# A change to a kernel

A Trainium2 kernel in Tile for eight cores. Each change is traced through the code before it is run; then its result is given, and at the end why.

## The inputs

From the reference program:

~~~python
kernel_name = 'mk_seq_preln_d1_jaxref_r4_b929b8'
~~~

The reference program's inputs, by name, type and shape, before any split over the cores:

~~~text
L0_attn_x: bfloat16 [4, 2048, 256]
L0_attn_W_in: bfloat16 [1024, 256]
L0_attn_conv_w: bfloat16 [512, 1, 4]
L0_attn_conv_b: bfloat16 [512]
L0_attn_W_x: bfloat16 [33, 512]
L0_attn_W_dt: bfloat16 [512, 1]
L0_attn_b_dt: bfloat16 [512]
L0_attn_A_log: bfloat16 [16]
L0_attn_D: bfloat16 [512]
L0_attn_W_out: bfloat16 [256, 512]
L0_ffn_w1_w: bfloat16 [1024, 256]
L0_ffn_w1_s: bfloat16 [1024]
L0_ffn_w2_w: bfloat16 [1024, 256]
L0_ffn_w2_s: bfloat16 [1024]
L0_ffn_h1_w: bfloat16 [1024, 1024]
L0_ffn_h1_s: bfloat16 [1024]
L0_ffn_h2_w: bfloat16 [1024, 1024]
L0_ffn_h2_s: bfloat16 [1024]
L0_ffn_w3_w: bfloat16 [256, 1024]
L0_ffn_w3_s: bfloat16 [256]
~~~

## The kernel

This version passes the check below. Lines that stand in the diff are not repeated here, as marked.

~~~python
import concourse.bass as bass
import concourse.tile as tile
from concourse import mybir
from concourse.masks import make_identity
BF = mybir.dt.bfloat16
# ... lines 6 to 16 stand in the diff
        "L0_ffn_w1_w": (eight, None),
        "L0_ffn_w1_s": (eight,),
        "L0_ffn_w2_w": (eight, None),
        "L0_ffn_w2_s": (eight,),
        "L0_ffn_h1_w": (eight, None),
        "L0_ffn_h1_s": (eight,),
        "L0_ffn_h2_w": (eight, None),
        "L0_ffn_h2_s": (eight,),
        "L0_ffn_w3_w": (eight, None),
        "L0_ffn_w3_s": (eight,),
        "L0_attn_W_out": (eight, None),
        "L0_attn_W_dt": ("hbm", None),
        "L0_attn_b_dt": ("hbm",),
        "L0_attn_D": ("hbm",),
    }
def kernel(tc, ins, outs):
    nc = tc.nc
    out = outs[0]
    x = ins["L0_attn_x"]
    pid = nc.partition_id()
    half = pid % 2
    batch = pid // 2
    with (
# ... lines 40 to 52 stand in the diff
        oth = 256 - half * 256
        for i, off in enumerate((own, oth, 512 + half * 256)):
            nc.sync.dma_start(
                out=wn[:, 2 * i : 2 * i + 2, :],
                in_=w_in[bass.ds(off, 256), :].rearrange("(k p) c -> p k c", p=128),
            )
        wx = cp.tile([33, 4, 128], BF, name="wx")
# ... lines 60 to 96 stand in the diff
            nc.tensor.transpose(pt[:, j, :33], wx[:, j, :], ident[:33, :33])
        nc.vector.tensor_copy(wxT[:], pt[:, :, :33])
        cwf = cp.tile([128, 4, 4], F32, name="cwf")
        nc.vector.tensor_copy(cwf[:], cw[:])
        cbf = cp.tile([128, 4], F32, name="cbf")
        nc.vector.tensor_copy(cbf[:], cb[:])
        bdtf = cp.tile([128, 2], F32, name="bdtf")
        nc.vector.tensor_copy(bdtf[:], bdt[:])
        dskf = cp.tile([128, 2], F32, name="dskf")
        nc.vector.tensor_copy(dskf[:], dsk[:])
# ... lines 107 to 365 stand in the diff
~~~

## The check

Each version is built for the chip and then run in the instruction-level simulator with its race detector on. The run must end, and the outputs must be finite and agree with the reference within bounds. A version can fail by a data race, a semaphore race, a deadlock, NaN or inf, wrong values, a read of memory that it has not written, or a refusal by the build. The simulator fills memory that was never written with NaN and refuses most reads of bytes that still belong to an earlier tile. Tile gives a tile its slot at its first write; tiles of one tag take their slots in the order in which the code first writes them, while other ready work may be reordered; a deadlock over slots is found when the kernel is built. The race detector takes semaphore waits and drains, with what follows from them, as order. Queue order serves between TensorE's matmuls and transposes, except in the row-tile case below; on another engine it does not order a compute instruction's write after an earlier compute instruction's read, whatever the distance. It also counts as data races, when nothing orders them, two engines on one PSUM bank and 32-partition quadrant, reads included; two matmuls from different row tiles of one tiling mode into one bank and quadrant; and two Pool instructions in which different Q7 cores both read or both write the same 16 partitions, the cores being counted from each operand's start partition. A wait on an engine's compute instruction covers its earlier compute instructions. Most reads of SBUF or PSUM bytes last written under another tensor's name are refused, padding included.

## Change 1, to the kernel above

~~~diff
--- before.py
+++ after.py
@@ -6,11 +6,11 @@
 F32 = mybir.dt.float32
 ALU = mybir.AluOpType
 ACTF = mybir.ActivationFunctionType
+ENG = mybir.EngineType
 CORES = [list(range(8))]
-SEQ = 2048
-T = 512
-NCH = SEQ // T
-TS = T // 8
+CHUNKS = (256, 512, 512, 512, 256)
+TM = max(CHUNKS)
+STARTS = tuple(sum(CHUNKS[:i]) for i in range(len(CHUNKS)))
 def input_shard_spec():
     eight = ("core_a", "core_b", "hbm")
     return {
@@ -40,13 +40,24 @@
         tc.sbuf_pool(name="const", bufs=1) as cp,
         tc.sbuf_pool(name="work", bufs=2) as wp,
         tc.sbuf_pool(name="scan", bufs=2) as sp,
-        tc.psum_pool(name="pmisc", bufs=3) as pm,
+        tc.psum_pool(name="pmisc", bufs=5) as pm,
         tc.psum_pool(name="py", bufs=1) as py,
-        tc.psum_pool(name="pf", bufs=3) as pf,
         tc.tile_pool(name="dram", bufs=2, space=bass.MemoryType.DRAM) as dp,
     ):
+        xts = {}
+        def load_x(c):
+            T, t0 = CHUNKS[c], STARTS[c]
+            xt = wp.tile([128, TM // 128, 256], BF, name="xt", tag="xt")
+            nc.sync.dma_start(
+                out=xt[:, : T // 128, :],
+                in_=x[bass.ds(batch, 1), t0 : t0 + T, :].rearrange("o (j p) d -> p (o j) d", p=128),
+            )
+            xts[c] = xt
+        load_x(0)
         ident = cp.tile([128, 128], BF, name="ident")
         make_identity(nc, ident[:])
+        mhalf = cp.tile([128, 4], F32, name="mhalf")
+        nc.vector.memset(mhalf[:], -0.5)
         wn = cp.tile([128, 6, 256], BF, name="wn")
         w_in = ins["L0_attn_W_in"]
         own = half * 256
@@ -60,37 +71,37 @@
         cw = cp.tile([128, 4, 4], BF, name="cw")
         cb = cp.tile([128, 4], BF, name="cb")
         for i, off in enumerate((own, oth)):
-            nc.sync.dma_start(
-                out=wx[:, 2 * i : 2 * i + 2, :],
-                in_=ins["L0_attn_W_x"][:, bass.ds(off, 256)].rearrange("r (k p) -> r k p", p=128),
-            )
-            nc.scalar.dma_start(
+            nc.gpsimd.dma_start(
                 out=cw[:, 2 * i : 2 * i + 2, :],
                 in_=ins["L0_attn_conv_w"][bass.ds(off, 256), :, :].rearrange("(k p) o t -> p k (o t)", p=128),
             )
             nc.scalar.dma_start(
+                out=wx[:, 2 * i : 2 * i + 2, :],
+                in_=ins["L0_attn_W_x"][:, bass.ds(off, 256)].rearrange("r (k p) -> r k p", p=128),
+            )
+            nc.gpsimd.dma_start(
                 out=cb[:, 2 * i : 2 * i + 2],
                 in_=ins["L0_attn_conv_b"][bass.ds(off, 256)].rearrange("(k p) -> p k", p=128),
             )
-        bdt = cp.tile([128, 2], BF, name="bdt")
-        nc.scalar.dma_start(out=bdt[:], in_=ins["L0_attn_b_dt"][:].rearrange("(k p) -> p k", p=128))
-        dsk = cp.tile([128, 2], BF, name="dsk")
-        nc.scalar.dma_start(out=dsk[:], in_=ins["L0_attn_D"][:].rearrange("(k p) -> p k", p=128))
         wdt = cp.tile([33, 256], BF, name="wdt")
         nc.vector.memset(wdt[:], 0.0)
         nc.scalar.dma_start(out=wdt[32:33, :], in_=ins["L0_attn_W_dt"][:, :].rearrange("e o -> o e"))
+        bdt = cp.tile([128, 2], BF, name="bdt")
+        nc.scalar.dma_start(out=bdt[:], in_=ins["L0_attn_b_dt"][:].rearrange("(k p) -> p k", p=128))
         alog = cp.tile([128, 16], BF, name="alog")
         nc.scalar.dma_start(out=alog[:], in_=ins["L0_attn_A_log"][:].unsqueeze(0).to_broadcast([128, 16]))
+        dsk = cp.tile([128, 2], BF, name="dsk")
+        nc.gpsimd.dma_start(out=dsk[:], in_=ins["L0_attn_D"][:].rearrange("(k p) -> p k", p=128))
         aneg = cp.tile([128, 16], F32, name="aneg")
         nc.scalar.activation(aneg[:], alog[:], ACTF.Exp)
         nc.vector.tensor_scalar_mul(aneg[:], aneg[:], -1.0)
         winT = cp.tile([128, 2, 6, 128], BF, name="winT")
-        for k in range(2):
-            for g in range(2):
+        for g in range(2):
+            for k in range(2):
                 pt = pm.tile([128, 3, 128], BF, name="pt", tag="m")
                 for j in range(3):
                     nc.tensor.transpose(pt[:, j, :], wn[:, 3 * g + j, 128 * k : 128 * k + 128], ident[:])
-                nc.vector.tensor_copy(winT[:, k, 3 * g : 3 * g + 3, :], pt[:])
+                nc.scalar.copy(winT[:, k, 3 * g : 3 * g + 3, :], pt[:])
         wxT = cp.tile([128, 4, 33], BF, name="wxT")
         pt = pm.tile([128, 4, 64], BF, name="pt", tag="m")
         for j in range(4):
@@ -107,259 +118,497 @@
         cdiag = cp.tile([128, 4, 4, 128], BF, name="cdiag")
         for e in range(4):
             for k in range(4):
-                nc.gpsimd.tensor_scalar_mul(cdiag[:, e, k, :], ident[:], cwf[:, e, k : k + 1])
+                nc.vector.tensor_scalar_mul(cdiag[:, e, k, :], ident[:], cwf[:, e, k : k + 1])
         ddiag = cp.tile([128, 2, 128], BF, name="ddiag")
         for e in range(2):
-            nc.gpsimd.tensor_scalar_mul(ddiag[:, e, :], ident[:], dskf[:, e : e + 1])
+            nc.vector.tensor_scalar_mul(ddiag[:, e, :], ident[:], dskf[:, e : e + 1])
+        state = cp.tile([128, 2, 16], F32, name="state")
+        nc.vector.memset(state[:], 0.0)
         NW1, NH, NW3, NWO = 256, 1024, 256, 128
         o_w1, o_w2, o_wo = 0, NW1, 2 * NW1
         o_h1 = 2 * NW1 + NWO
         o_h2 = o_h1 + NH
         o_w3 = o_h2 + NH
         NTOT = o_w3 + NW3
-        wmine = wp.tile([128, NTOT], BF, name="wmine", tag="oall", bufs=1)
         wall = cp.tile([128, 8, NTOT], BF, name="wall")
-        for nm, sn, rows, cols, off in (
-            ("w1_w", "w1_s", 128, 256, o_w1),
-            ("w2_w", "w2_s", 128, 256, o_w2),
-            ("W_out", None, 32, 512, o_wo),
-            ("h1_w", "h1_s", 128, 1024, o_h1),
-            ("h2_w", "h2_s", 128, 1024, o_h2),
-            ("w3_w", "w3_s", 32, 1024, o_w3),
-        ):
-            pre = "L0_ffn_" if sn else "L0_attn_"
-            wnat = wp.tile([128, 1024], BF, name="wnat", tag="wnat")
-            nc.sync.dma_start(out=wnat[:rows, :cols], in_=ins[pre + nm][:, :])
-            if sn:
-                sc = wp.tile([128, 1], BF, name="sc", tag="sc")
-                nc.scalar.dma_start(out=sc[:rows, :], in_=ins[pre + sn][:].unsqueeze(1))
-                scf = wp.tile([128, 1], F32, name="scf", tag="scf")
-                nc.vector.tensor_copy(scf[:rows, :], sc[:rows, :])
-                nc.vector.tensor_scalar_mul(wnat[:rows, :cols], wnat[:rows, :cols], scf[:rows, :])
-            nb = cols // 128
-            for b0 in range(0, nb, 4):
-                n = min(4, nb - b0)
-                pt = pm.tile([128, n, rows], BF, name="pt", tag="m")
+        def weights():
+            wmine = wp.tile([128, NTOT], BF, name="wmine", tag="oall", bufs=1)
+            loads = []
+            for q, (nm, sn, rows, cols, off) in enumerate(
+                (
+                    ("w1_w", "w1_s", 128, 256, o_w1),
+                    ("w2_w", "w2_s", 128, 256, o_w2),
+                    ("W_out", None, 32, 512, o_wo),
+                    ("h1_w", "h1_s", 128, 1024, o_h1),
+                    ("h2_w", "h2_s", 128, 1024, o_h2),
+                    ("w3_w", "w3_s", 32, 1024, o_w3),
+                )
+            ):
+                pre = "L0_ffn_" if sn else "L0_attn_"
+                wnat = wp.tile([128, 1024], BF, name="wnat", tag=f"wnat{q % 3}", bufs=1)
+                nc.sync.dma_start(out=wnat[:rows, :cols], in_=ins[pre + nm][:, :])
+                sc = None
+                if sn:
+                    sc = wp.tile([128, 1], BF, name="sc", tag="sc", bufs=5)
+                    nc.sync.dma_start(out=sc[:rows, :], in_=ins[pre + sn][:].unsqueeze(1))
+                loads.append((wnat, sc, rows, cols, off))
+                if q == 2 or q == 5:
+                    yield
+                    for wnat, sc, rows, cols, off in loads:
+                        if sc is not None:
+                            scf = wp.tile([128, 1], F32, name="scf", tag="scf")
+                            nc.vector.tensor_copy(scf[:rows, :], sc[:rows, :])
+                            nc.vector.tensor_scalar_mul(wnat[:rows, :cols], wnat[:rows, :cols], scf[:rows, :])
+                        nb = cols // 128
+                        pt = pm.tile([128, nb, rows], BF, name="pt", tag="m")
+                        for j in range(nb):
+                            nc.tensor.transpose(
+                                pt[:, j, :], wnat[:rows, 128 * j : 128 * j + 128], ident[:rows, :rows]
+                            )
+                        nc.scalar.copy(
+                            wmine[:, off : off + nb * rows].rearrange("p (j r) -> p j r", r=rows), pt[:]
+                        )
+                        yield
+                    loads = []
+            with tc.collective(replica_groups=CORES, shared_outs=[wall[:]], sems=1) as cc:
+                (recv,) = cc.sems
+                cc.remote_dma_broadcast_einops(wall[:], wmine[:], remote_sem=recv, repeat="R p f -> S p R f")
+                cc.wait_inc(recv, 16, acquire=[wall[:]])
+        def ln_stats(src):
+            n = len(src)
+            st = wp.tile([128, 4, 6], F32, name="lnst", tag="lnst")
+            mv = wp.tile([128, 4, 2], F32, name="lnmv", tag="lnmv")
+            rs = wp.tile([128, 4, 1], F32, name="lnrs", tag="lnrs")
+            p = src[0].shape[0]
+            for j in range(n):
+                nc.vector.bn_stats(st[:p, j, :], src[j])
+            for j in range(n):
+                nc.vector.bn_aggr(mv[:p, j, :], st[:p, j, :])
+            nc.vector.tensor_scalar_add(rs[:p, :n, :], mv[:p, :n, 1:2], 1e-5)
+            nc.gpsimd.tensor_tensor(rs[:p, :n, :], rs[:p, :n, :], mhalf[:p, :n].unsqueeze(2), ALU.pow)
+            return mv, rs
+        def ln_norm(src, dst, st):
+            mv, rs = st
+            p = src[0].shape[0]
+            for j in range(len(src)):
+                nc.vector.tensor_scalar(dst[j], src[j], mv[:p, j, 0:1], rs[:p, j, :], ALU.subtract, ALU.mult)
+        halo = cp.tile([128, 4, 4], BF, name="halo")
+        class A:
+            def __init__(self, c):
+                self.c, self.T = c, CHUNKS[c]
+            def stats(self):
+                n = self.T // 128
+                xt = xts.pop(self.c)
+                self.src = [xt[:, j, :] for j in range(n)]
+                self.st = ln_stats(self.src)
+            def norm(self):
+                T, n = self.T, self.T // 128
+                xn = wp.tile([128, TM // 128, 256], BF, name="xn", tag="xn", bufs=1)
+                ln_norm(self.src, [xn[:, j, :] for j in range(n)], self.st)
+                self.xnT = wp.tile([128, 2, TM], BF, name="xnT", tag="xnT")
+                pt = pm.tile([128, 2, TM], BF, name="pt", tag="m")
                 for j in range(n):
-                    nc.tensor.transpose(
-                        pt[:, j, :], wnat[:rows, 128 * (b0 + j) : 128 * (b0 + j) + 128], ident[:rows, :rows]
-                    )
-                nc.any.tensor_copy(
-                    wmine[:, off + b0 * rows : off + (b0 + n) * rows].rearrange("p (j r) -> p j r", r=rows), pt[:]
-                )
-        with tc.collective(replica_groups=CORES, shared_outs=[wall[:]], sems=1) as cc:
-            (recv,) = cc.sems
-            cc.remote_dma_broadcast_einops(wall[:], wmine[:], remote_sem=recv, repeat="R p f -> S p R f")
-            cc.wait_inc(recv, 16, acquire=[wall[:]])
-        xres = cp.tile([128, NCH, 2, 256], BF, name="xres")
-        for c in range(NCH):
-            for b in range(4):
-                nc.scalar.dma_start(
-                    out=xres[64 * (b % 2) : 64 * (b % 2) + 64, c, b // 2, :],
-                    in_=x[b, bass.ds(c * T + pid * TS, TS), :],
-                )
-        state = cp.tile([128, 2, 16], F32, name="state")
-        nc.vector.memset(state[:], 0.0)
-        mhalf = cp.tile([128, 4], F32, name="mhalf")
-        nc.vector.memset(mhalf[:], -0.5)
-        def layernorm(src, dst, n):
-            st = wp.tile([128, n, 6], F32, name="lnst", tag=f"lnst{n}")
-            mv = wp.tile([128, n, 2], F32, name="lnmv", tag=f"lnmv{n}")
-            rs = wp.tile([128, n, 1], F32, name="lnrs", tag=f"lnrs{n}")
-            for j in range(n):
-                nc.vector.bn_stats(st[:, j, :], src[j])
-                nc.vector.bn_aggr(mv[:, j, :], st[:, j, :])
-            nc.vector.tensor_scalar_add(rs[:], mv[:, :, 1:2], 1e-5)
-            nc.gpsimd.tensor_tensor(rs[:], rs[:], mhalf[:, :n].unsqueeze(2), ALU.pow)
-            for j in range(n):
-                nc.vector.tensor_scalar(dst[j], src[j], mv[:, j, 0:1], rs[:, j, :], ALU.subtract, ALU.mult)
-        prev_xpad = [None]
-        def stage_a(c):
-            xt = wp.tile([128, 4, 256], BF, name="xt", tag="xt")
-            nc.sync.dma_start(
-                out=xt[:],
-                in_=x[bass.ds(batch, 1), c * T : (c + 1) * T, :].rearrange("o (j p) d -> p (o j) d", p=128),
-            )
-            xn = wp.tile([128, 4, 256], BF, name="xn", tag="xn")
-            layernorm([xt[:, j, :] for j in range(4)], [xn[:, j, :] for j in range(4)], 4)
-            xnT = wp.tile([128, 2, T], BF, name="xnT", tag="xnT")
-            pt = pm.tile([128, 2, T], BF, name="pt", tag="m")
-            for j in range(4):
-                for k in range(2):
-                    nc.tensor.transpose(
-                        pt[:, k, 128 * j : 128 * j + 128], xn[:, j, 128 * k : 128 * k + 128], ident[:]
-                    )
-            nc.scalar.copy(xnT[:], pt[:])
-            xpad = wp.tile([128, 4, T + 4], BF, name="xpad", tag="xpad")
-            if c == 0:
-                nc.vector.memset(xpad[:, :, 0:4], 0.0)
-            else:
-                nc.gpsimd.tensor_copy(xpad[:, :, 0:4], prev_xpad[0][:, :, T : T + 4])
-            prev_xpad[0] = xpad
-            xc = wp.tile([128, 4, T], BF, name="xc", tag="xc")
-            for e in range(4):
-                pp = pm.tile([128, T], F32, name="pp", tag="m")
-                for k in range(2):
-                    nc.tensor.matmul(pp[:], lhsT=winT[:, k, e, :], rhs=xnT[:, k, :], start=k == 0, stop=k == 1)
-                nc.scalar.copy(xpad[:, e, 4 : T + 4], pp[:])
-            for e in range(4):
-                pp = pm.tile([128, T], F32, name="pp", tag="m")
-                for k in range(4):
-                    nc.tensor.matmul(
-                        pp[:], lhsT=cdiag[:, e, k, :], rhs=xpad[:, e, k + 1 : k + 1 + T], start=k == 0, stop=k == 3
-                    )
-                nc.scalar.activation(xc[:, e, :], pp[:], ACTF.Silu, bias=cbf[:, e : e + 1])
-            ps = pm.tile([33, T], F32, name="ps", tag="m")
-            for e in range(4):
-                nc.tensor.matmul(ps[:], lhsT=wxT[:, e, :], rhs=xc[:, e, :], start=e == 0, stop=e == 3)
-            ssm = wp.tile([33, T], BF, name="ssm", tag="ssm")
-            nc.vector.tensor_copy(ssm[:], ps[:])
-            bcd = dp.tile([32, T], BF, name="bcd", tag="bcd")
-            nc.sync.dma_start(out=bcd[:, :], in_=ssm[0:32, :])
-            bc = wp.tile([128, 32, T], BF, name="bc", tag="bc", bufs=1)
-            for q in range(4):
-                nc.sync.dma_start(
-                    out=bc[:, 8 * q : 8 * q + 8, :],
-                    in_=bcd[8 * q : 8 * q + 8, :].unsqueeze(0).to_broadcast([128, 8, T]),
-                )
-            dt = wp.tile([128, 2, T], BF, name="dt", tag="dt")
-            dtx = wp.tile([128, 2, T], BF, name="dtx", tag="dtx")
-            for e in range(2):
-                pp = pm.tile([128, T], F32, name="pp", tag="m")
-                nc.tensor.matmul(pp[:], lhsT=wdt[:, 128 * e : 128 * e + 128], rhs=ssm[:], start=True, stop=True)
-                nc.scalar.activation(dt[:, e, :], pp[:], ACTF.Softplus, bias=bdtf[:, e : e + 1])
-            nc.vector.tensor_tensor(dtx[:], dt[:], xc[:, 0:2, :], ALU.mult)
-            return xnT, xc, bc, dt, dtx
-        def stage_s(c, st):
-            xnT, xc, bc, dt, dtx = st
-            yy = wp.tile([128, 8, 2, TS], BF, name="yy", tag="yy")
-            for e in range(2):
-                yp = py.tile([128, T], F32, name="yp", tag=f"yp{e}")
-                for k in range(2):
-                    nc.tensor.matmul(yp[:], lhsT=winT[:, k, 4 + e, :], rhs=xnT[:, k, :], start=k == 0, stop=False)
-                nc.tensor.matmul(yp[:], lhsT=ddiag[:, e, :], rhs=xc[:, e, :], start=False, stop=False)
-                for g in range(4):
-                    a = sp.tile([128, 4, T], BF, name="a", tag="a", bufs=2)
-                    u = sp.tile([128, 4, T], BF, name="u", tag="u")
-                    h = sp.tile([128, 4, T], BF, name="h", tag="h")
-                    for d in range(4):
-                        nc.scalar.activation(a[:, d, :], dt[:, e, :], ACTF.Exp, scale=aneg[:, 4 * g + d : 4 * g + d + 1])
-                    ueng = nc.gpsimd if g % 2 else nc.vector
-                    ueng.tensor_tensor(
-                        u[:], bc[:, 4 * g : 4 * g + 4, :], dtx[:, e, :].unsqueeze(1).to_broadcast([128, 4, T]), ALU.mult
-                    )
-                    for d in range(4):
-                        nc.vector.tensor_tensor_scan(
-                            h[:, d, :], a[:, d, :], u[:, d, :], state[:, e, 4 * g + d : 4 * g + d + 1], ALU.mult, ALU.add
-                        )
-                    nc.gpsimd.tensor_copy(state[:, e, 4 * g : 4 * g + 4].unsqueeze(2), h[:, :, T - 1 : T])
-                    hc = sp.tile([128, 4, T], BF, name="hc", tag="hc")
-                    nc.gpsimd.tensor_tensor(hc[:], h[:], bc[:, 16 + 4 * g : 20 + 4 * g, :], ALU.mult)
-                    for d in range(4):
-                        nc.tensor.matmul(yp[:], lhsT=ident[:], rhs=hc[:, d, :], start=False, stop=(g == 3 and d == 3))
-                nc.scalar.activation(
-                    yy[:, :, e, :], yp[:].rearrange("p (s i) -> p s i", s=8), ACTF.Silu
-                )
-            yall = wp.tile([128, 8, 2, TS], BF, name="yall", tag="yall")
-            with tc.collective(replica_groups=CORES, shared_outs=[yall[:]], sems=1) as cc:
-                (recv,) = cc.sems
-                inc = cc.remote_dma_broadcast_einops(
-                    yall[:].rearrange("p r k i -> p (r k i)"),
-                    yy[:].rearrange("p s k i -> p (s k i)"),
-                    remote_sem=recv,
-                    rearrange="R p (S f) -> S p (R f)",
-                )
-                cc.wait_inc(recv, inc, acquire=[yall[:]])
-            return yall
-        def stage_f(c, yall):
-            x1 = wp.tile([128, 2, 256], F32, name="x1", tag="x1")
-            for m in range(2):
-                po = pf.tile([128, 256], F32, name="po", tag="f")
-                for r in range(4):
-                    h_, k = r // 2, r % 2
-                    lh = wp.tile([128, 2, TS], BF, name="lh", tag="lh", bufs=3)
-                    nc.gpsimd.tensor_copy(lh[:, 0, :], yall[:, 4 * m + h_, k, :])
-                    nc.gpsimd.tensor_copy(lh[:, 1, :], yall[:, 4 * m + 2 + h_, k, :])
-                    nc.tensor.matmul(
-                        po[:],
-                        lhsT=lh[:].rearrange("p a b -> p (a b)"),
-                        rhs=wall[:, :, o_wo + 32 * r : o_wo + 32 * r + 32],
-                        start=r == 0,
-                        stop=r == 3,
-                    )
-                nc.vector.tensor_tensor(x1[:, m, :], po[:], xres[:, c, m, :], ALU.add)
-            xn = wp.tile([128, 2, 256], BF, name="xn2", tag="xn2")
-            layernorm([x1[:, m, :] for m in range(2)], [xn[:, m, :] for m in range(2)], 2)
-            zT = wp.tile([128, 2, 256], BF, name="zT", tag="zT")
-            pt = pf.tile([128, 2, 256], BF, name="ptf", tag="f")
-            for m in range(2):
-                for k in range(2):
-                    nc.tensor.transpose(pt[:, k, 128 * m : 128 * m + 128], xn[:, m, 128 * k : 128 * k + 128], ident[:])
-            nc.vector.tensor_copy(zT[:], pt[:])
-            g1 = wp.tile([128, 8, 256], BF, name="g1", tag="g1", bufs=1)
-            for o in range(8):
-                pz = pf.tile([128, 2, 256], F32, name="pz", tag="f")
-                for w, off in enumerate((o_w1, o_w2)):
+                    for k in range(2):
+                        nc.tensor.transpose(
+                            pt[:, k, 128 * j : 128 * j + 128], xn[:, j, 128 * k : 128 * k + 128], ident[:]
+                        )
+                nc.scalar.copy(self.xnT[:, :, :T], pt[:, :, :T])
+            def inproj(self):
+                T = self.T
+                self.xpad = xpad = wp.tile([128, 4, TM + 4], BF, name="xpad", tag="xpad", bufs=1)
+                if self.c == 0:
+                    nc.vector.memset(xpad[:, :, 0:4], 0.0)
+                else:
+                    nc.scalar.copy(xpad[:, :, 0:4], halo[:])
+                for e in range(4):
+                    pp = pm.tile([128, TM], F32, name="pp", tag="m")
                     for k in range(2):
                         nc.tensor.matmul(
-                            pz[:, w, :],
-                            lhsT=wall[:, o, off + 128 * k : off + 128 * k + 128],
-                            rhs=zT[:, k, :],
+                            pp[:, :T], lhsT=winT[:, k, e, :], rhs=self.xnT[:, k, :T], start=k == 0, stop=k == 1
+                        )
+                    nc.scalar.copy(xpad[:, e, 4 : T + 4], pp[:, :T])
+                nc.scalar.copy(halo[:], xpad[:, :, T : T + 4])
+            def conv(self):
+                T = self.T
+                self.xc = wp.tile([128, 4, TM], BF, name="xc", tag="xc")
+                for e in range(4):
+                    pp = pm.tile([128, TM], F32, name="pp", tag="m")
+                    for k in range(4):
+                        nc.tensor.matmul(
+                            pp[:, :T],
+                            lhsT=cdiag[:, e, k, :],
+                            rhs=self.xpad[:, e, k + 1 : k + 1 + T],
                             start=k == 0,
-                            stop=k == 1,
-                        )
-                sg = wp.tile([128, 256], BF, name="sg", tag="sg")
-                nc.scalar.activation(sg[:], pz[:, 0, :], ACTF.Silu)
-                nc.vector.tensor_tensor(g1[:, o, :], pz[:, 1, :], sg[:], ALU.mult)
-            src = g1
-            for l, off in enumerate((o_h1, o_h2)):
+                            stop=k == 3,
+                        )
+                    nc.scalar.activation(self.xc[:, e, :T], pp[:, :T], ACTF.Silu, bias=cbf[:, e : e + 1])
+            def ssm_(self):
+                T = self.T
+                ps = pm.tile([33, TM], F32, name="ps", tag="m")
+                for e in range(4):
+                    nc.tensor.matmul(
+                        ps[:, :T], lhsT=wxT[:, e, :], rhs=self.xc[:, e, :T], start=e == 0, stop=e == 3
+                    )
+                ssm = wp.tile([33, TM], BF, name="ssm", tag="ssm")
+                nc.scalar.copy(ssm[:, :T], ps[:, :T])
+                bcd = dp.tile([32, T], BF, name="bcd", tag="bcd")
+                nc.sync.dma_start(out=bcd[:, :], in_=ssm[0:32, :T])
+                self.bb, self.cc = [], []
+                for q in range(4):
+                    for lst, nm, r in ((self.bb, "bb", 4 * q), (self.cc, "cc_", 16 + 4 * q)):
+                        dst = wp.tile([128, 4, TM], BF, name=nm, tag=nm, bufs=6 if nm == "bb" else 5)
+                        nc.sync.dma_start(
+                            out=dst[:, :, :T],
+                            in_=bcd[r : r + 4, :].unsqueeze(0).to_broadcast([128, 4, T]),
+                        )
+                        lst.append(dst)
+                self.dt = wp.tile([128, 2, TM], BF, name="dt", tag="dt")
+                for e in range(2):
+                    pp = pm.tile([128, TM], F32, name="pp", tag="m")
+                    nc.tensor.matmul(
+                        pp[:, :T], lhsT=wdt[:, 128 * e : 128 * e + 128], rhs=ssm[:, :T], start=True, stop=True
+                    )
+                    nc.scalar.activation(self.dt[:, e, :T], pp[:, :T], ACTF.Softplus, bias=bdtf[:, e : e + 1])
+            def dtx_(self):
+                T = self.T
+                self.dtx = wp.tile([128, 2, TM], BF, name="dtx", tag="dtx")
+                nc.vector.tensor_tensor(
+                    self.dtx[:, :, :T], self.dt[:, :, :T], self.xc[:, 0:2, :T], ALU.mult
+                )
+        class S:
+            def __init__(self, a):
+                self.a, self.c, self.T = a, a.c, a.T
+                self.av, self.hv = {}, {}
+            def exps(self, i):
+                T, g, e = self.T, i // 2, i % 2
+                t = sp.tile([128, 4, TM], BF, name="a", tag="a", bufs=5)
+                for d in range(4):
+                    nc.scalar.activation(
+                        t[:, d, :T], self.a.dt[:, e, :T], ACTF.Exp, scale=aneg[:, 4 * g + d : 4 * g + d + 1]
+                    )
+                self.av[i] = t
+            def yinit(self):
+                T, a = self.T, self.a
+                self.yp = []
+                for e in range(2):
+                    yp = py.tile([128, TM], F32, name="yp", tag=f"yp{e}")
+                    for k in range(2):
+                        nc.tensor.matmul(
+                            yp[:, :T], lhsT=winT[:, k, 4 + e, :], rhs=a.xnT[:, k, :T], start=k == 0, stop=False
+                        )
+                    nc.tensor.matmul(yp[:, :T], lhsT=ddiag[:, e, :], rhs=a.xc[:, e, :T], start=False, stop=False)
+                    self.yp.append(yp)
+            def scan(self, i, mid=None):
+                T, g, e = self.T, i // 2, i % 2
+                a = self.av.pop(i)
+                u = sp.tile([128, 4, TM], BF, name="u", tag="u")
+                h = sp.tile([128, 4, TM], BF, name="h", tag="h", bufs=3)
+                self.hv[i] = h
+                nc.vector.tensor_tensor(
+                    u[:, :, :T],
+                    self.a.bb[g][:, :, :T],
+                    self.a.dtx[:, e, :T].unsqueeze(1).to_broadcast([128, 4, T]),
+                    ALU.mult,
+                )
+                for p in range(2):
+                    for d in (2 * p, 2 * p + 1):
+                        nc.vector.tensor_tensor_scan(
+                            h[:, d, :T],
+                            a[:, d, :T],
+                            u[:, d, :T],
+                            0.0 if self.c == 0 else state[:, e, 4 * g + d : 4 * g + d + 1],
+                            ALU.mult,
+                            ALU.add,
+                        )
+                    if p == 0 and mid:
+                        mid()
+                    nc.gpsimd.tensor_copy(
+                        state[:, e, 4 * g + 2 * p : 4 * g + 2 * p + 2].unsqueeze(2), h[:, 2 * p : 2 * p + 2, T - 1 : T]
+                    )
+                    nc.gpsimd.tensor_tensor(
+                        h[:, 2 * p : 2 * p + 2, :T],
+                        h[:, 2 * p : 2 * p + 2, :T],
+                        self.a.cc[g][:, 2 * p : 2 * p + 2, :T],
+                        ALU.mult,
+                    )
+            def dsum(self, i):
+                T, g, e = self.T, i // 2, i % 2
+                h = self.hv.pop(i)
+                for d in range(4):
+                    nc.tensor.matmul(
+                        self.yp[e][:, :T], lhsT=ident[:], rhs=h[:, d, :T], start=False, stop=(g == 3 and d == 3)
+                    )
+            def gate(self):
+                T, ts = self.T, self.T // 8
+                self.yy = wp.tile([128, 8, 2, ts], BF, name="yy", tag="yy", bufs=1)
+                for e in range(2):
+                    nc.scalar.activation(
+                        self.yy[:, :, e, :], self.yp[e][:, :T].rearrange("p (s i) -> p s i", s=8), ACTF.Silu
+                    )
+        class F:
+            def __init__(self, s):
+                self.c, self.T, self.yy = s.c, s.T, s.yy
+                self.ts, self.nt = self.T // 8, self.T // 2
+                self.nm, self.rows = max(1, self.nt // 128), min(128, self.nt)
+            def send(self):
+                ts, pid_ = self.ts, pid
+                self.yall = wp.tile([128, 8, 2, ts], BF, name="yall", tag="yall", bufs=1)
+                with tc.collective(replica_groups=CORES, shared_outs=[self.yall[:]], sems=1) as cc:
+                    (recv,) = cc.sems
+                    inc = cc.remote_dma_broadcast_einops(
+                        self.yall[:].rearrange("p r k i -> p (r k i)"),
+                        self.yy[:].rearrange("p s k i -> p (s k i)"),
+                        remote_sem=recv,
+                        rearrange="R p (S f) -> S p (R f)",
+                    )
+                    cc.wait_inc(recv, inc, acquire=[self.yall[:]])
+                t0 = STARTS[self.c]
+                self.xr = wp.tile([128, TM // 256, 256], BF, name="xr", tag="xr")
+                for b in range(4):
+                    p0, m = (b * ts) % 128, (b * ts) // 128
+                    nc.sync.dma_start(out=self.xr[p0 : p0 + ts, m, :], in_=x[b, bass.ds(t0 + pid * ts, ts), :])
+            def outproj(self):
+                nt, rows = self.nt, self.rows
+                yv = self.yall[:].rearrange("p (b h) k i -> p b h k i", h=2)
+                yc = wp.tile([128, 4, 256], BF, name="yc", tag="yc", bufs=1)
+                for r in range(4):
+                    nc.vector.tensor_copy(
+                        yc[:, r, :nt].rearrange("p (b i) -> p b i", b=4), yv[:, :, r // 2, r % 2, :]
+                    )
+                self.px = px = py.tile([128, TM // 256, 256], F32, name="px", tag="px")
+                for m in range(self.nm):
+                    for r in range(4):
+                        nc.tensor.matmul(
+                            px[:rows, m, :],
+                            lhsT=yc[:, r, 128 * m : 128 * m + rows],
+                            rhs=wall[:, :, o_wo + 32 * r : o_wo + 32 * r + 32],
+                            start=r == 0 and m == 0,
+                            stop=False,
+                            skip_group_check=True,
+                        )
+                    nc.tensor.matmul(
+                        px[:rows, m, :],
+                        lhsT=ident[:rows, :rows],
+                        rhs=self.xr[:rows, m, :],
+                        start=False,
+                        stop=True,
+                        skip_group_check=True,
+                    )
+            def stats(self):
+                self.src = [self.px[: self.rows, m, :] for m in range(self.nm)]
+                self.st = ln_stats(self.src)
+            def norm(self):
+                nt, rows = self.nt, self.rows
+                xn = wp.tile([128, TM // 256, 256], BF, name="xn2", tag="xn2", bufs=1)
+                ln_norm(self.src, [xn[:rows, m, :] for m in range(self.nm)], self.st)
+                self.zT = wp.tile([128, 2, 256], BF, name="zT", tag="zT", bufs=1)
+                pt = pm.tile([128, 2, 256], BF, name="ptf", tag="m")
+                for m in range(self.nm):
+                    for k in range(2):
+                        nc.tensor.transpose(
+                            pt[:, k, 128 * m : 128 * m + rows],
+                            xn[:rows, m, 128 * k : 128 * k + 128],
+                            ident[:rows, :rows],
+                        )
+                nc.scalar.copy(self.zT[:, :, :nt], pt[:, :, :nt])
+            def glu(self):
+                nt = self.nt
+                self.sg = wp.tile([128, 8, 256], BF, name="sg", tag="hh0", bufs=1)
+                self.z2 = wp.tile([128, 8, 256], BF, name="z2", tag="g1", bufs=1)
+                for o in range(0, 8, 2):
+                    for dst, off in ((self.sg, o_w1), (self.z2, o_w2)):
+                        pz = pm.tile([128, 2, 256], F32, name="pz", tag="m")
+                        for q in range(2):
+                            for k in range(2):
+                                nc.tensor.matmul(
+                                    pz[:, q, :nt],
+                                    lhsT=wall[:, o + q, off + 128 * k : off + 128 * k + 128],
+                                    rhs=self.zT[:, k, :nt],
+                                    start=k == 0,
+                                    stop=k == 1,
+                                )
+                        if dst is self.sg:
+                            nc.scalar.activation(dst[:, o : o + 2, :nt], pz[:, :, :nt], ACTF.Silu)
+                        else:
+                            nc.scalar.copy(dst[:, o : o + 2, :nt], pz[:, :, :nt])
+            def gmul(self, p):
+                v = slice(4 * p, 4 * p + 4)
+                nc.vector.tensor_tensor(
+                    self.z2[:, v, : self.nt], self.z2[:, v, : self.nt], self.sg[:, v, : self.nt], ALU.mult
+                )
+                self.src_ = self.z2
+            def hid(self, l):
+                nt, off = self.nt, (o_h1, o_h2)[l]
                 dst = wp.tile([128, 8, 256], BF, name=f"hh{l}", tag=("hh0", "g1")[l], bufs=1)
-                for o in range(8):
-                    pz = pf.tile([128, 256], F32, name="pz", tag="f")
+                for o2 in range(4):
+                    pz = pm.tile([128, 2, 256], F32, name="pz", tag="m")
+                    for q in range(2):
+                        for k in range(8):
+                            nc.tensor.matmul(
+                                pz[:, q, :nt],
+                                lhsT=wall[:, 2 * o2 + q, off + 128 * k : off + 128 * k + 128],
+                                rhs=self.src_[:, k, :nt],
+                                start=k == 0,
+                                stop=k == 7,
+                            )
+                    nc.scalar.activation(dst[:, 2 * o2 : 2 * o2 + 2, :nt], pz[:, :, :nt], ACTF.Gelu)
+                    yield
+                self.src_ = dst
+            def w3(self):
+                rows, nm = self.rows, self.nm
+                for m in range(nm):
                     for k in range(8):
                         nc.tensor.matmul(
-                            pz[:],
-                            lhsT=wall[:, o, off + 128 * k : off + 128 * k + 128],
-                            rhs=src[:, k, :],
-                            start=k == 0,
+                            self.px[:rows, m, :],
+                            lhsT=self.src_[:, k, 128 * m : 128 * m + rows],
+                            rhs=wall[:, :, o_w3 + 32 * k : o_w3 + 32 * k + 32],
+                            start=False,
                             stop=k == 7,
-                        )
-                    nc.scalar.activation(dst[:, o, :], pz[:], ACTF.Gelu)
-                src = dst
-            osend = wp.tile([128, 2, 256], BF, name="osend", tag="osend")
-            for m in range(2):
-                po = pf.tile([128, 256], F32, name="po", tag="f")
-                for k in range(8):
-                    nc.tensor.matmul(
-                        po[:],
-                        lhsT=src[:, k, 128 * m : 128 * m + 128],
-                        rhs=wall[:, :, o_w3 + 32 * k : o_w3 + 32 * k + 32],
-                        start=k == 0,
-                        stop=k == 7,
-                    )
-                nc.vector.tensor_tensor(osend[:, m, :], po[:], x1[:, m, :], ALU.add)
-            oall = wp.tile([128, 8, 2, 256], BF, name="oall", tag="oall", bufs=1)
-            with tc.collective(replica_groups=CORES, shared_outs=[oall[:]], sems=1) as cc:
-                (recv,) = cc.sems
-                inc = cc.remote_dma_broadcast_einops(
-                    oall[:].rearrange("p r m d -> p r (m d)"),
-                    osend[:].rearrange("p m d -> p (m d)"),
-                    remote_sem=recv,
-                    repeat="R p f -> S p R f",
-                )
-                cc.wait_inc(recv, inc, acquire=[oall[:]])
-            for b in range(4):
-                nc.sync.dma_start(
-                    out=out[b, c * T : (c + 1) * T, :].rearrange("(r i) d -> i r d", r=8),
-                    in_=oall[64 * (b % 2) : 64 * (b % 2) + 64, :, b // 2, :],
-                )
-        pend = None
-        sts = {0: stage_a(0)}
-        for c in range(NCH):
-            yall = stage_s(c, sts.pop(c))
-            if c + 1 < NCH:
-                sts[c + 1] = stage_a(c + 1)
-            if pend is not None:
-                stage_f(*pend)
-            pend = (c, yall)
-        stage_f(*pend)
+                            skip_group_check=True,
+                        )
+                self.osend = wp.tile([128, nm, 256], BF, name="osend", tag="osend", bufs=1)
+                nc.scalar.copy(self.osend[:rows], self.px[:rows, :nm, :])
+            def finish(self):
+                nm, ts, T = self.nm, self.ts, self.T
+                oall = wp.tile([128, 8, nm, 256], BF, name="oall", tag="oall", bufs=1)
+                with tc.collective(replica_groups=CORES, shared_outs=[oall[:]], sems=1) as cc:
+                    (recv,) = cc.sems
+                    inc = cc.remote_dma_broadcast_einops(
+                        oall[:].rearrange("p r m d -> p r (m d)"),
+                        self.osend[:].rearrange("p m d -> p (m d)"),
+                        remote_sem=recv,
+                        repeat="R p f -> S p R f",
+                    )
+                    cc.wait_inc(recv, inc, acquire=[oall[:]])
+                t0 = STARTS[self.c]
+                for b in range(4):
+                    p0, m = (b * ts) % 128, (b * ts) // 128
+                    nc.sync.dma_start(
+                        out=out[b, t0 : t0 + T, :].rearrange("(r i) d -> i r d", r=8),
+                        in_=oall[p0 : p0 + ts, :, m, :],
+                    )
+        def run(gen, k=None):
+            while k is None or k > 0:
+                try:
+                    next(gen)
+                except StopIteration:
+                    return
+                if k is not None:
+                    k -= 1
+        n = len(CHUNKS)
+        with tc.manual_schedule():
+            a = A(0)
+            a.stats()
+            a.norm()
+            a.inproj()
+            a.conv()
+            a.ssm_()
+            load_x(1)
+            w = weights()
+            run(w, 1)
+            nxt = A(1)
+            nxt.stats()
+            a.dtx_()
+            s = S(a)
+            for i in range(3):
+                s.exps(i)
+            f_old = f = s_old = None
+            for c in range(n):
+                last = c + 1 == n
+                s.scan(0)
+                if f_old:
+                    run(f_old.g2)
+                if not last:
+                    nxt.norm()
+                    nxt.inproj()
+                if c == 0:
+                    s.yinit()
+                s.exps(3)
+                if s_old:
+                    s_old.dsum(7)
+                    s_old.gate()
+                    f = F(s_old)
+                    f.send()
+                if not last:
+                    nxt.conv()
+                    if c + 2 < n:
+                        load_x(c + 2)
+                s.scan(1)
+                if f_old:
+                    f_old.w3()
+                    f_old.finish()
+                    f_old = None
+                if c > 0:
+                    s.yinit()
+                s.dsum(0)
+                if not last:
+                    nxt.ssm_()
+                s.exps(4)
+                s.scan(2)
+                s.dsum(1)
+                if not last:
+                    nxt.dtx_()
+                s.exps(5)
+                if c == 0:
+                    run(w, 3)
+                if f:
+                    f.outproj()
+                s.scan(3, f.stats if f else None)
+                s.dsum(2)
+                if c == 0:
+                    run(w, 2)
+                if f:
+                    f.norm()
+                    f.glu()
+                s.exps(6)
+                s.scan(4)
+                s.dsum(3)
+                if c == 0:
+                    run(w)
+                s.exps(7)
+                s.scan(5, (lambda: f.gmul(0)) if f else None)
+                s.dsum(4)
+                if f:
+                    f.gmul(1)
+                    g1 = f.hid(0)
+                    run(g1, 2)
+                s.scan(6)
+                s.dsum(5)
+                if f:
+                    run(g1)
+                if c + 2 < n:
+                    nn = A(c + 2)
+                    nn.stats()
+                ns = None
+                if not last:
+                    ns = S(nxt)
+                    ns.exps(0)
+                    ns.exps(1)
+                s.scan(7)
+                s.dsum(6)
+                if f:
+                    f.g2 = f.hid(1)
+                    run(f.g2, 2)
+                if not last:
+                    ns.exps(2)
+                    nxt = nn if c + 2 < n else None
+                    s_old, s = s, ns
+                    f_old = f
+            s.dsum(7)
+            s.gate()
+            g = F(s)
+            g.send()
+            if f:
+                run(f.g2)
+                f.w3()
+                f.finish()
+            g.outproj()
+            g.stats()
+            g.norm()
+            g.glu()
+            g.gmul(0)
+            g.gmul(1)
+            run(g.hid(0))
+            run(g.hid(1))
+            g.w3()
+            g.finish()
~~~

### Trace

1. Hunks in diff order.
 - Constants: `CHUNKS = (256, 512, 512, 512, 256)`, `TM` = 512, `STARTS` = 0, 256, 768, 1280, 1792.
 - Pools: `pmisc` 3 to 5 bufs, `pf` removed; `load_x` added at the front and `mhalf` moved there.
 - Constant loads: queues changed between SP, ACT and Pool; winT copies go to ACT.
 - `cdiag` and `ddiag` are built on `nc.vector`; `state` is moved up.
 - `weights()` becomes a generator; tags `wnat0..2`, `sc` (5), `scf`, `oall`.
 - Classes A, S and F: `bb` 6 bufs, `cc_` 5, `a` 5, `h` 3, `px` in `py`, `halo` in const.
 - Driver loop under `tc.manual_schedule()`.

2. PSUM banks. `pm` tag "m" holds 5 slots. Among its largest tiles are `[128, 2, 512]` BF and `[128, 512]` F32, each 2048 bytes, and `[128, nb, rows]` BF with nb = 8 and rows = 128, also 2048 bytes. `py` holds `yp0`, `yp1` and `px` (`2*256*4` = 2048). That is 5 + 3 = 8 banks, which fits exactly.

3. Accumulation in `px`. Only `start=r == 0 and m == 0` clears bits, for the whole bank. The m = 1 half finds clear bits and overwrites, then adds, as the Trainium skill's PSUM page describes for one first_mm per bank. `w3` later adds with `start=False` onto set bits, which gives the residual. Rows are 128 for both sizes (nt = 128 or 256), so every quadrant is covered. In `glu` and `hid`, the q = 1 start clears bits only after the q = 0 group is complete. This is sound.

4. Shapes at the ends. For T = 256, ts = 32, the `xr` rows are 0, 32, 64, 96 with m = 0. For T = 512, ts = 64, p0 is 0, 64, 0, 64 and m is 0, 0, 1, 1. The output uses the same p0 and m with `(r i)`, so i = ts. `halo` takes `xpad[:, :, T : T + 4]`, the last four inputs of the chunk, after all four copies. These agree.

5. Scan state. On chunk 0 the initial value is 0.0; otherwise it is `state`, which Pool wrote on the previous chunk from `h[..., T-1]` before the in-place multiply. That multiply overwrites h after the Pool read, and Tile records the dependency and generates the semaphore. `dsum` reads the multiplied h. The values are right.

6. SBUF space. Several buffer counts grew, so is there room? Const, in bytes with 32-byte padding:
 - ident 256, mhalf 32, wn 3072, wx 1024, cw 32, cb 32, wdt 512, bdt 32, alog 32, dsk 32, aneg 64: 5120.
 - winT 3072, wxT 288, cwf 64, cbf 32, bdtf 32, dskf 32, cdiag 4096, ddiag 512, state 128: 8256.
 - wall 8 * 2944 * 2 = 47104, halo 32.
 Const total: 60512.

7. Work pool:
 - xt 2 * 2048 = 4096, oall 8192, wnat0..2 6144, sc 160, scf 64, lnst 192, lnmv 64, lnrs 64: 18976.
 - xn 2048, xnT 4096, xpad 4128, xc 8192, ssm 2048: 20512, running 39488.
 - bb 6 * 4096 = 24576, cc_ 5 * 4096 = 20480, dt 4096, dtx 4096: running 92736.
 - yy 2048, yall 2048, xr 2048, yc 2048, xn2 1024, zT 1024, hh0 4096, g1 4096, osend 1024: 19456, running 112192.
 Scan pool: a 20480, u 8192, h 12288: 40960.

8. Total: 60512 + 112192 + 40960 = 213664 bytes. The SBUF page of the Trainium skill gives 224 KiB active less 16 KiB of descriptor scratch, so 208 KiB = 212992. The sum is 672 bytes over. Without any padding, const drops by 184 and work by 238, which gives 213242, still 250 over. All three pools are open together and every tag is written, so no term drops out unless slots of different tags are shared, and the tags are what share slots. The finding stands if the scratch is the full 16 KiB; the page says "about" for the usable size.

9. Slot waits in the driver. Chunk 0 holds four `cc_` slots. Chunk 1's `ssm_` comes after `s.scan(1)` and writes four more with bufs = 5. q = 0 takes the fifth, q = 1 waits for scan(1), q = 2 for scan(3), q = 3 for scan(5), because `cc[2]` is read by scans 4 and 5. These DMAs are on `nc.sync`.

10. What follows on that queue? At c = 0, `run(w, 2)` after scan(3) issues the `h1_w`, `h2_w` and `w3_w` loads on `nc.sync`, behind the q = 3 DMA in code order. The same call then issues `nc.vector.tensor_copy(scf...)` on the h1 scale, before scan(4) in code order. If `manual_schedule` keeps each engine's code order, SP waits for scan(5), DVE waits for an h1 load behind it, and scan(5) is behind DVE: a cycle. The DMA page of the Trainium skill says that the issuing sequencer does the waiting before dispatch. If ready work may still be moved, the h1 loads pass ahead and there is no cycle. The printed lines do not settle which holds.

11. Other slots. `a`: exps(5) needs scan(0), which is earlier. `h`: scan(3) needs dsum(0), issued earlier. `xt`: `load_x(c + 2)` follows `nxt.norm()`. `yp`: `yinit` for c > 0 follows `s_old.gate()`. `g1` and `hh0`: `hid(1)` writes `g1` after `hid(0)` has read z2; the next `glu` follows `f_old.w3`. `px`: `outproj` follows the copy in `w3`. These close.

12. Engine legality. Pool's compute touches only SBUF (`rs`, `state`, `h` among others). PSUM is read by DVE (`bn_stats`, `tensor_scalar`, `tensor_copy`), with one PSUM tensor each, and by ACT. BF PSUM tiles are written by transposes with even runs. `wall` is read first at c = 1, after the acquire at c = 0. These close.

13. Weighing. The space total exceeds the stated limit with and without padding and does not depend on a schedule, so a refusal at allocation ranks first. The SP/DVE cycle of step 10 is a second fault, conditional on strict order. Arithmetic and PSUM use look right. The forecast is a build refusal for lack of SBUF space, with a slot deadlock next.

Verdict before the run: the build refuses it (chance of passing: 33 in 100).

### Result

The version was refused by the build.

~~~text
ValueError: Not enough space for pool "scan" with 40 kb per partition, max_allocated=0 in MemoryType.SB. There was 39.1875 kb per partition left
Pool allocated at kernel.py:48
~~~

## Trying a fix

Step 8 found this fault. Pool "scan" needs 40 kb, which is 40960 bytes, and 39.1875 kb, which is 40128, were left. The shortfall is 832 bytes, not 672. One `ssm` slot gives back 1024. The queue of step 10 is mended too.

~~~diff
--- before.py
+++ after.py
@@ -147,9 +147,9 @@
                 pre = "L0_ffn_" if sn else "L0_attn_"
                 wnat = wp.tile([128, 1024], BF, name="wnat", tag=f"wnat{q % 3}", bufs=1)
-                nc.sync.dma_start(out=wnat[:rows, :cols], in_=ins[pre + nm][:, :])
+                nc.gpsimd.dma_start(out=wnat[:rows, :cols], in_=ins[pre + nm][:, :])
                 sc = None
                 if sn:
                     sc = wp.tile([128, 1], BF, name="sc", tag="sc", bufs=5)
-                    nc.sync.dma_start(out=sc[:rows, :], in_=ins[pre + sn][:].unsqueeze(1))
+                    nc.gpsimd.dma_start(out=sc[:rows, :], in_=ins[pre + sn][:].unsqueeze(1))
                 loads.append((wnat, sc, rows, cols, off))
                 if q == 2 or q == 5:
@@ -250,5 +250,5 @@
                         ps[:, :T], lhsT=wxT[:, e, :], rhs=self.xc[:, e, :T], start=e == 0, stop=e == 3
                     )
-                ssm = wp.tile([33, TM], BF, name="ssm", tag="ssm")
+                ssm = wp.tile([33, TM], BF, name="ssm", tag="ssm", bufs=1)
                 nc.scalar.copy(ssm[:, :T], ps[:, :T])
                 bcd = dp.tile([32, T], BF, name="bcd", tag="bcd")
~~~

The space left becomes 41152 bytes against 40960, so 192 are spare. The next `ssm` copy waits only for the previous chunk's `bcd` DMA and two matmuls, all earlier. The weight loads now sit on Pool behind scan(3), so the `cc_` DMA that waits for scan(5) no longer stands before them. A slot cycle or a race that the refusal hid remains the main risk. Chance of passing: 72 in 100.

The patched version passed the check.

The run confirms that the allocation now fits and that the check finds no other fault; the patched version was not run on a chip. The patch cures the fault. It gives up the second `ssm` slot and the change's SP queue for the weight loads, a move no run tested alone. A single `xr` slot would also free 1024 bytes. "The weight loads now sit on Pool behind scan(3)" holds for the last three weights; `run(w, 1)` issues the first three before scan(0).

## Why change 1 failed

SBUF pools that are open together share one budget per partition, and within a pool, without `offset=`, each tag reserves its own slots for as long as the pool is open. The allocator applies this when the kernel is built, whatever the schedule. Before the change `bc` had one slot, `a` two and `wnat` a single tag, and the pools fitted. The change split `bc` into `bb` and `cc_` and raised their counts and those of `a` and `h`.

On a chip. The build refuses this version, so no program exists and nothing reaches a chip.

The trace in hindsight. The forecast was right. Steps 6 to 8 decided it by adding the pools. Step 8 is off in "The sum is 672 bytes over": the message makes it 832. The other 160 bytes are not in the printed tiles; a reserve or a helper's tile is likely. The message does not tell whether the usable size or the sum of the tiles was off.

Step 12 has a false detail, "with even runs": the transposes into `pt[:, j, :33]` have runs of 33. They are harmless, because each run starts on a 4-byte boundary and the half-word zeroed after it is column 33, which `pt[:, :, :33]` does not read.

Step 10's possible SP and DVE cycle stays open: the refusal came before it could show, and the patched version takes the weight loads off SP, so its pass does not tell whether the cycle was real.

To carry over. When a change raises `bufs` or adds tags in several SBUF pools, add every tag's slots in bytes per partition across all open pools, and see whether staging tiles used only early hold tags of their own.
